# A change to a kernel

A Trainium2 kernel in raw Bass. Each change is traced through the code before it is run; then its result is given, and at the end why.

## The inputs

The reference program's inputs, by name, type and shape:

~~~text
x: float32 [625, 512]
src: int32 [10000]
dst: int32 [10000]
edge_attr_64: float32 [10000, 64]
edge_weight: float32 [10000]
node_vec1: float32 [625, 1]
L0_gnn_W_e: float32 [8, 512, 64]
L0_gnn_W_r: float32 [8, 512, 64]
L0_gnn_a: float32 [8, 320]
L0_ffn_w_gate: float32 [1408, 512]
L0_ffn_w_up: float32 [1408, 512]
L0_ffn_w_down: float32 [512, 1408]
L1_gnn_Wm: float32 [512, 256]
L1_gnn_bm: float32 [256]
L1_gnn_W1: float32 [512, 128]
L1_gnn_b1: float32 [128]
L1_gnn_gamma: float32 [128]
L1_gnn_beta: float32 [128]
L1_gnn_W2: float32 [128, 512]
L1_gnn_b2: float32 [512]
L1_ffn_gate_w: float32 [512, 8]
L1_ffn_W1: float32 [8, 512, 64]
L1_ffn_W2: float32 [8, 64, 512]
L1_ffn_W3: float32 [8, 512, 64]
L2_gnn_Ws: float32 [3, 576, 512]
L2_gnn_bs: float32 [3, 512]
L2_gnn_gammas: float32 [3, 512]
L2_gnn_betas: float32 [3, 512]
L2_ffn_Wg: float32 [512, 8]
L2_ffn_W1: float32 [8, 512, 64]
L2_ffn_b1: float32 [8, 64]
L2_ffn_W2: float32 [8, 64, 512]
L2_ffn_b2: float32 [8, 512]
L3_gnn_f_w1: float32 [64, 16]
L3_gnn_f_b1: float32 [16]
L3_gnn_f_w2: float32 [16, 16]
L3_gnn_f_b2: float32 [16]
L3_gnn_s1_w: float32 [4, 16, 512]
L3_gnn_s1_b: float32 [4, 512]
L3_gnn_b1_w: float32 [4, 16, 512]
L3_gnn_b1_b: float32 [4, 512]
L3_gnn_wq: float32 [4, 512, 512]
L3_gnn_bq: float32 [4, 512]
L3_gnn_wk: float32 [4, 512, 512]
L3_gnn_bk: float32 [4, 512]
L3_gnn_wv: float32 [4, 512, 512]
L3_gnn_bv: float32 [4, 512]
L3_gnn_wo: float32 [4, 512, 512]
L3_gnn_bo: float32 [4, 512]
L3_gnn_s2_w: float32 [4, 16, 512]
L3_gnn_s2_b: float32 [4, 512]
L3_gnn_b2_w: float32 [4, 16, 512]
L3_gnn_b2_b: float32 [4, 512]
L3_gnn_m_w1: float32 [4, 512, 512]
L3_gnn_m_b1: float32 [4, 512]
L3_gnn_m_w2: float32 [4, 512, 512]
L3_gnn_m_b2: float32 [4, 512]
L3_ffn_gate_w: float32 [8, 512]
L3_ffn_biases: float32 [8]
L3_ffn_w1: float32 [8, 512, 1024]
L3_ffn_w3: float32 [8, 512, 1024]
L3_ffn_w2: float32 [8, 1024, 512]
L3_ffn_sw1: float32 [512, 1024]
L3_ffn_sw3: float32 [512, 1024]
L3_ffn_sw2: float32 [1024, 512]
~~~

## The kernel

This version passes the check below. Parts that the changes do not touch are left out, as marked.

~~~python
from contextlib import ExitStack, contextmanager
import numpy as np
import concourse.bass as bass
from concourse import mybir
F32, F32R, BF16, I16, I32, U32 = (mybir.dt.float32, mybir.dt.float32r, mybir.dt.bfloat16,
                                  mybir.dt.int16, mybir.dt.int32, mybir.dt.uint32)
ALU, ACT, AX = mybir.AluOpType, mybir.ActivationFunctionType, mybir.AxisListType
N, E, D = 625, 10000, 512
P, NT = 125, 5
ET = E // P
GROUPS = ET // 4
CHUNKS = GROUPS // 2
PAIR_ROWS = 128 * 3053
K4 = D // 128
HEADS0, DH0 = 8, 64
# ... lines 16 to 19 left out
BANK = 512
# ... lines 21 to 23 left out
MARKS = ET // STEPS
# ... lines 25 to 41 left out
class Tally:
    def __init__(self, engine):
        self.engine, self.count, self.turn, self.per, self.base = engine, {}, None, {}, {}
    def add(self, sem, n=1):
        self.count[sem.name] = self.count.get(sem.name, 0) + n
        return self.now(sem)
    def now(self, sem):
        c = self.count.get(sem.name, 0)
        if self.turn is None:
            return c
        return self.turn * self.per.get(sem.name, 0) + c
# ... lines 53 to 55 left out
        self.turn, self.per, before = turn, per, dict(self.count)
# ... lines 57 to 63 left out
SLOT_LOADS = (0, 2, 6, 11, SLOTS_X)
# ... lines 65 to 81 left out
def groups_of(u):
    return ([(j, c, WIDTHS[u]) for j in range(2) for c in range(K4)]
            + [(2, c, D) for c in range(WIDTHS[u] // 128)])
# ... lines 85 to 115 left out
def bcast(row, at, n, parts):
    return row[bass.ds(at, n)].partition_broadcast(parts)
class Slot:
    def __init__(self, ap, filled, taken):
        self.ap, self.filled, self.taken = ap, filled, taken
class Slots:
    def __init__(self, slots, tally):
        self.slots, self.tally, self.turn = slots, tally, {"T": 0, "W": 0, "N": 0}
    def next(self, kind):
        s = self.slots[kind][self.turn[kind] % 2]
        self.turn[kind] += 1
        first = self.tally.turn is None and self.tally.count.get(s.filled.name, 0) == 0
        before = None if first else self.tally.now(s.filled)
        return s, self.tally.add(s.filled), before
    def skip(self, **kinds):
        for kind, n in kinds.items():
            for _ in range(n):
                self.next(kind)
    def align(self):
        self.turn = {"T": 0, "W": 0, "N": 0}
def program(nc, a, out, loops):
    ctx = ExitStack()
    def sb(name, shape, dt=F32):
        return ctx.enter_context(nc.sbuf_tensor(name, shape, dt))
    def passing(name, shape, dt=F32):
        with nc.sbuf_tensor(name, shape, dt) as t:
            return t
    def sem(name):
        return ctx.enter_context(nc.semaphore(name))
# ... lines 145 to 148 left out
    y_slots = nc.dram_tensor("y_slots", [ROWS_A_SLOT * SLOTS_X, D], F32, kind="Internal").ap()
# ... lines 150 to 156 stand in the diff
        CNT = CNT_ROWS[0:P, :, :]
        MASK_FLAT = sb("MASK", [P, NT * N + 1], BF16)
        MASK = MASK_FLAT[:, 0:NT * N].rearrange("p (a b) -> p a b", a=NT)
        CWP = MASK_FLAT[:, 0:4 * ET].rearrange("p (e c) -> p e c", c=4)
        G_ROWS = sb("G", [128, NT, N])
        G = G_ROWS[0:P, :, :]
# ... lines 163 to 168 stand in the diff
        PC = sb("PC", [128, 3 * K4 * BLOCKS])
# ... lines 170 to 172 left out
        ONES = sb("ONES", [128, 128])
# ... lines 174 to 188 left out
        SIDX = sb("SIDX", [128, ET], U32)
        FS_ROWS = sb("FS", [128, 9 * ET])
        FS = FS_ROWS[0:P, :].rearrange("p (r e) -> p r e", r=9)
# ... lines 192 to 204 stand in the diff
        WG = sb("WG", [128, 3, K4, 8])
        BI = sb("BI", [P, 8])
# ... lines 207 to 218 stand in the diff
            MODR = passing("MODR", [128, 2, D], F32R)
        ctx.enter_context(nc.sbuf_tensor("AR_rest", [128, PR_ + R_END], F32))
        def view(at, parts, *shape, dt=F32):
            n = 1
            for s in shape:
                n *= s
            words = n if dt in (F32, I32, U32) else (n + 1) // 2
            v = AR[0:parts, at:at + words]
            if dt != F32:
                v = v.bitcast(dt)[:, 0:n]
            if len(shape) == 1:
                return v
            names = "abc"[:len(shape)]
            return v.rearrange(f"p ({' '.join(names)}) -> p {' '.join(names)}",
                               **{k: s for k, s in zip(names[1:], shape[1:])})
# ... lines 234 to 241 left out
        HOT = [HOT0, HOT1]
# ... lines 243 to 250 left out
        Z = [WR[0:P, 0, 1, D * b:D * (b + 1)] for b in range(4)]
# ... lines 252 to 257 left out
        FIRST = WR[:, 0, 0, :]
        ERR = [FIRST[0:P, 256 * b:256 * (b + 1)].rearrange("p (a b) -> p a b", a=4) for b in range(2)]
        S1 = [FIRST[0:P, 512 + 256 * b:512 + 256 * (b + 1)].bitcast(BF16).rearrange(
            "p (a b) -> p a b", a=4) for b in range(PARTS)]
# ... lines 262 to 268 stand in the diff
        XGT = [MODW[:, b, :].rearrange("p (c n) -> p c n", c=K4) for b in range(2)]
        HTX = [MODW[:, 2 + b, :].rearrange("p (c n) -> p c n", c=K4) for b in range(2)]
        YO = [BR[:, b, :] for b in range(2)]
# ... lines 272 to 279 left out
        SEAT = FS_ROWS[0:P, 456:456 + 2 * NT]
# ... lines 281 to 292 stand in the diff
        HB = view(V_, P, NT, 128)
        HBT = view(V_ + 640, 128, N)
        GE = [[view(PT_ + 1250 + 512 * (2 * b + i), P, D) for i in range(2)] for b in range(2)]
        EMB = view(PT_, 64, N)
        EMN = view(PT_ + 625, 64, N)
        EMR = view(PT_ + 1250, 64, N)
        ZC = view(PT_ + 1875, 16, N)
# ... lines 300 to 308 stand in the diff
            return WR[:, s, j, :].rearrange("p (c n) -> p c n", c=K4)[:, :, 0:n]
        PS = ctx.enter_context(nc.psum_tensor("PS", [128, 8 * BANK], F32))
        slots = {}
        for kind, at, size in (("T", 0, BANK), ("W", 2 * BANK, 2 * BANK), ("N", 6 * BANK, BANK)):
# ... lines 313 to 319 stand in the diff
        loaded = [sem("weights_in_0"), sem("weights_in_1")]
# ... lines 321 to 327 left out
        uv_ready, hr_split = sem("uv_ready"), sem("hr_split")
        ids_in = [sem(f"edge_ids_in_{b}") for b in range(2)]
        apart_ready, from_ready, hot_built = sem("apart_ready"), sem("from_ready"), sem("hot_built")
        diff_filled, diff_taken, score_ready = sem("diff_filled"), sem("diff_taken"), sem("score_ready")
        weighed_ready = sem("weighed_ready")
        scattered = sem("scores_scattered")
# ... lines 334 to 338 left out
        graph_filled, graph_taken = sem("graph_filled"), sem("graph_taken")
# ... lines 340 to 346 stand in the diff
        bent_ready, slope_ready, bend_ready = sem("bent_ready"), sem("slope_ready"), sem("bend_ready")
# ... lines 348 to 350 left out
        weights_summed, prob_ready = sem("weights_summed"), sem("prob_ready")
        relu_ready = sem("relu_ready")
        last_prob_ready, bias_added = sem("last_prob_ready"), sem("bias_added")
        absw_ready, kept_ready, quant_ready = sem("absw_ready"), sem("kept_ready"), sem("quant_ready")
# ... lines 355 to 381 left out
        def loads(sp):
# ... lines 383 to 388 left out
            def load(mats):
                k = batch[0]
                batch[0] += 1
                if k >= 2:
                    sp.wait_ge(weights_used, k - 1)
                for dst, src in mats:
                    sp.dma_start(dst, src).then_inc(loaded[k % 2], 16)
                    landed[k % 2] += 16
            def mat(s, j, name, at=None):
                src = a[name] if at is None else a[name][at]
                return WR[:, s, j, :], src
# ... lines 400 to 410 left out
            for b in range(2):
                sp.dma_start(pair_sums[b].rearrange("(p q) c -> p (q c)", p=128)
                             .rearrange("p (a q) -> p a q", a=2),
                             FLAT[1].unsqueeze(1).broadcast_to([128, 2, 3053])).then_inc(sums_cleared, 16)
            edge_ids(0)
            edge_ids(1)
            sp.dma_start(pair_scores.rearrange("(p q) h -> p (q h)", p=128)
                         .rearrange("p (a q) -> p a q", a=8),
                         FLAT[0].unsqueeze(1).broadcast_to([128, 8, 3053])).then_inc(scores_cleared, 16)
            load([mat(1, 0, "gate", 0), mat(1, 1, "up", 0), mat(1, 2, "down", 0)])
            sp.wait_ge(hr_split, NT)
# ... lines 422 to 424 left out
            for g in range(4, GROUPS + 1):
                if g < GROUPS:
                    sp.wait_ge(edge_read, g - 3)
                    edge_rows(g)
                j = (g - 1) // 2
# ... lines 430 to 459 stand in the diff
                  (WR[:, 0, 2, 0:D], a["W2"])])
            load([mat(1, j, x) for j, x in enumerate(("e_W1", "e_W3", "e_W2"))])
            load([mat(0, j, "Wtop", j) for j in range(3)])
            load([(WR[0:64, 1, 0, 0:3 * D], a["Wbot"]), (WR[64:128, 1, 0, 0:3 * D], a["Wbot"]),
# ... lines 464 to 471 left out
            def mlp_rows(i):
# ... lines 473 to 475 left out
                sp.dma_start(BR[0:P, 2, :], bcast(a["brow"], i * 3 * D + 2 * D, D, P)).then_inc(br2_in, 16)
            sp.dma_start(EMN, bcast(a["noise"], 0, N, 64)).then_inc(noise_in, 16)
# ... lines 478 to 520 left out
            def slot_rows(b):
                lo, hi = SLOT_LOADS[b], SLOT_LOADS[b + 1]
# ... lines 523 to 538 left out
        def _(sp):
# ... lines 540 to 545 left out
        def _(pe):
            n = Tally("pe")
            psum = Slots(slots, n)
            mm = nc.tensor.matmul
            def fill(kind):
                s, _, before = psum.next(kind)
                if before is not None:
                    pe.wait_ge(s.taken, before)
                return s
# ... lines 555 to 568 left out
            def tile(t):
                return slice(P * t, P * (t + 1))
            def turn_y(ready):
                for t in range(NT):
                    s = fill("T")
                    if ready is not None:
                        pe.wait_ge(ready, n.add(ready))
                    for c in range(K4):
                        last = nc.tensor.transpose(s.ap[:, P * c:P * (c + 1)],
                                                   Y[0:P, t, 128 * c:128 * (c + 1)], ID[0:P, 0:P])
                    last.then_inc(s.filled, 1)
                all_taken("T")
            def transpose_y():
                turn_y(y_ready)
            def all_taken(kinds):
                for kind in kinds:
                    for s in slots[kind]:
                        pe.wait_ge(s.taken, n.now(s.filled))
# ... lines 587 to 641 left out
            pe.wait_ge(uv_ready, 1)
# ... lines 643 to 648 left out
            s = fill("W")
# ... lines 650 to 662 stand in the diff
                    mm(PS[0:128, at:at + size], ZB[:, 0:128], ZB[:, 0:size], start=True,
# ... lines 664 to 669 left out
            def difference(m):
                g, j = divmod(m, 4)
                if j == 0:
                    pe.wait_ge(hot_built, NT * (g + 1))
# ... lines 674 to 682 stand in the diff
# ... lines 683 to 692 left out
            pe.wait_ge(hr_split, NT)
            for m in range(ET + 4):
                if m == 4:
                    zero(ea)
                if m < ET:
                    difference(m)
                if m >= 4:
# ... lines 700 to 723 stand in the diff
            def turn_head(k):
                pe.wait_ge(weights_summed, k + 1)
                if k:
                    pe.wait_ge(heads_taken, k)
                for c in range(NT):
                    last = nc.tensor.transpose(TURNED[:, c, 0:P], SP0[k % 4][:, tile(c)], ID[0:P, 0:P])
# ... lines 730 to 735 stand in the diff
            for k in range(HEADS_ALL):
# ... lines 737 to 742 stand in the diff
                    o = fill("N")
# ... lines 744 to 753 left out
            pe.wait_ge(raw_taken, HEADS_ALL)
            pe.wait_ge(heads_taken, HEADS_ALL)
# ... lines 756 to 950 left out
            def gate(k):
# ... lines 952 to 960 left out
            def up(k):
# ... lines 962 to 975 left out
            def down(k):
# ... lines 977 to 979 left out
                n, rows = sum_of(k), rows_of(k)
# ... lines 981 to 995 left out
            def ranks():
# ... lines 997 to 999 left out
                at = 7 * BANK
# ... lines 1001 to 1029 left out
        def _(act):
# ... lines 1031 to 1033 left out
            def take(kind):
                s, k, _ = psum.next(kind)
                act.wait_ge(s.filled, k)
                return s
            def tile(t):
                return slice(P * t, P * (t + 1))
            for rows, name in ((SRC_ROWS, "src_p"), (DST_ROWS, "dst_p"), (WEIGHT_ROWS, "edge_weight")):
# ... lines 1041 to 1048 stand in the diff
                   .then_inc(small_in, 16)
            act.dma_start(BI[:, :], bcast(a["biases"], 0, 8, P)).then_inc(small_in, 16)
# ... lines 1051 to 1060 left out
            s, k, _ = psum.next("N")
            act.wait_ge(s.taken, k)
            fn(EXP_ROWS, WEIGHT_ROWS, ACT.Exp, bias=SM[0:ET, 3:4]).then_inc(exp_ready, 1)
            n.add(exp_ready)
            psum.skip(N=2)
# ... lines 1066 to 1087 stand in the diff
                    act.wait_ge(ids_in[g // 2 % 2], 32 * (g // 4 + 1))
                if q >= 4:
                    act.wait_ge(from_ready, q - 3)
                fn(APART[q % 4], IDB[g // 2 % 2][0:P, 0, 500 * (g % 2):500 * (g % 2 + 1)], ACT.Abs,
                   bias=NODE[:, 1, k:k + 1]).then_inc(apart_ready, 1)
            def from_hot(q):
                act.wait_ge(apart_ready, q + 1)
                if q >= 4:
                    act.wait_ge(hot_built, q - 3)
                fn(FROM[q % 4], APART[q % 4], ACT.Relu, bias=1.0, scale=-1.0).then_inc(from_ready, 1)
            def magnitude(m):
                if not 0 <= m < ET:
                    return
                act.wait_ge(diff_filled, m + 1)
                if m >= 4:
                    act.wait_ge(score_ready, m - 3)
                fn(Z[m % 4], DIFF[m % 4], ACT.Abs).then_inc(diff_taken, 1)
# ... lines 1105 to 1107 left out
            for g in range(GROUPS):
                b = g % 2
                m = 4 * (g - 1)
                for k in range(NT):
# ... lines 1112 to 1115 left out
                    if k == 0:
# ... lines 1117 to 1119 left out
                        fn(S1[g % PARTS][:, :, 0:64], ER[g % 4], ACT.Copy).then_inc(high_ready, 1)
                    if k == 2:
                        act.wait_ge(edge_read, g + 1)
                        fn(S1[g % PARTS][:, :, 64:128], ERR[b], ACT.Copy).then_inc(middle_ready, 1)
                    if k == 4:
                        act.wait_ge(last_ready, g + 1)
                        fn(S2[g % PARTS][:, :, 0:64], ERR[b], ACT.Copy).then_inc(low_ready, 1)
                    if k in (1, 3, 4):
                        magnitude(m + (1, 3, 4).index(k))
# ... lines 1129 to 1134 stand in the diff
            done = [0]
            def quantized(u, late=False):
                def magnitudes(k):
                    j, c, width = groups[k]
# ... lines 1139 to 1146 stand in the diff
                for k, (j, c, width) in enumerate(groups):
                    if late:
                        yield
# ... lines 1150 to 1156 stand in the diff
                    if k == len(groups) - 1:
                        done[0] += len(groups)
# ... lines 1159 to 1195 stand in the diff
                if k + 3 < HEADS_ALL:
# ... lines 1197 to 1207 stand in the diff
                pass
            psum.skip(N=NT)
            for s in slots["N"]:
                act.wait_ge(s.filled, n.now(s.filled))
            psum.align()
            def ffn_unit(chunks=K4, scaled=False, between=lambda: None):
# ... lines 1214 to 1222 left out
                if scaled:
                    for t in range(NT):
                        s = take("T")
                        fn(CT8[:, tile(t)], s.ap[0:8, 0:P], ACT.Copy).then_inc(s.taken, 1)
# ... lines 1227 to 1247 left out
            for t in range(NT):
                s, k, _ = psum.next("N")
# ... lines 1250 to 1265 left out
            for t in range(NT):
                s, k, _ = psum.next("N")
# ... lines 1268 to 1292 left out
            with act.Fori(0, BLOCKS) as i, n.loop(i, BLOCKS, loops, "block"):
# ... lines 1294 to 1297 left out
                for h in range(HEADS3):
                    psum.skip(W=1)
                    s = take("W")
                    fn(KT[:, h, :], s.ap[:, 0:N], ACT.Identity,
                       bias=PC[:, bass.ds(i * 12 + 4 + h, 1)]).then_inc(s.taken, 1)
# ... lines 1303 to 1329 left out
                for m in range(K4):
                    s = take("W")
                    fn(HT[:, m, :], s.ap[:, 0:N], ACT.Relu,
                       bias=PC[:, bass.ds(i * 12 + 8 + m, 1)]).then_inc(s.taken, 1)
# ... lines 1334 to 1371 left out
        def _(pool):
# ... lines 1373 to 1401 left out
            def put_scores(m):
                pool.wait_ge(score_ready, m + 1)
# ... lines 1404 to 1415 left out
            def signed(u):
# ... lines 1417 to 1434 stand in the diff
                    inverse_roots([t - 1])
                if k % 3 == 2 and k >= 5:
                    next(ahead, None)
# ... lines 1438 to 1502 left out
        def _(dve):
# ... lines 1504 to 1506 left out
            def take(kind):
                s, k, _ = psum.next(kind)
                dve.wait_ge(s.filled, k)
                return s
            def step(ins):
                ins.then_inc(vector_step, 1)
                dve.wait_ge(vector_step, n.add(vector_step))
# ... lines 1514 to 1519 left out
            def tile(t):
                return slice(P * t, P * (t + 1))
# ... lines 1522 to 1585 left out
            def mark(i):
# ... lines 1587 to 1595 left out
                at = slice(MARKS * i, MARKS * (i + 1))
# ... lines 1597 to 1599 left out
            def total(i):
                at = slice(MARKS * i, MARKS * (i + 1))
# ... lines 1602 to 1604 left out
                v.tensor_scalar(CW[0:P, at, 0], found[:, :, 0], 1.0, None, ALU.add).then_inc(s.taken, 1)
                dve.wait_ge(s.taken, n.now(s.filled))
                v.tensor_tensor(CW[0:P, at, 1], FS[:, 5, at], FS[:, 0, at], ALU.add).then_inc(totals_ready, 1)
            for i in range(STEPS):
# ... lines 1609 to 1612 left out
                    continue
# ... lines 1614 to 1626 stand in the diff
                                     AX.X, ALU.add))
# ... lines 1628 to 1630 left out
            v.tensor_tensor(UV[:, :, 0:8], part[0], part[1], ALU.subtract).then_inc(uv_ready, 1)
# ... lines 1632 to 1635 left out
            v.tensor_tensor(REST, s.ap[0:96, 0:N], VROW[:, :], ALU.subtract).then_inc(s.taken, 1)
            dve.wait_ge(s.taken, n.now(s.filled))
            v.tensor_copy(VROW[32:64, :], REST[32:64, :])
# ... lines 1639 to 1645 stand in the diff
                    dve.wait_ge(ids_in[g // 2 % 2], 32 * (g // 4 + 1))
                dve.wait_ge(from_ready, q + 1)
                v.scalar_tensor_tensor(
                    HOT[g % 2][0:P, k, :], IDB[g // 2 % 2][0:P, 1, 500 * (g % 2):500 * (g % 2 + 1)],
# ... lines 1650 to 1656 stand in the diff
                    dve.wait_ge(scattered, 16 * (m - SCORES_AHEAD + 1))
                v.tensor_reduce(TS[0:P, m % SCORES_AHEAD, :], Z[m % 4].rearrange("p (h d) -> p h d", d=DH0),
                                AX.X, ALU.add).then_inc(score_ready, 1)
# ... lines 1660 to 1687 left out
            dve.wait_ge(apart_ready, 1)
# ... lines 1689 to 1694 stand in the diff
                high_rest(g)
# ... lines 1696 to 1703 left out
# ... lines 1704 to 1725 stand in the diff
            def raw_scores(k):
                t, h = divmod(k, HEADS0)
                if h == 0:
                    dve.wait_ge(pairs_in[t % 2], 32 * (t // 2 + 1))
# ... lines 1730 to 1736 stand in the diff
            def shift(k):
                t, h = divmod(k, HEADS0)
                z = SH[:, t % 2, h, :]
                dve.wait_ge(raw_taken, k + 1)
# ... lines 1741 to 1744 left out
            def weighted(k):
                t, h = divmod(k, HEADS0)
                z = SP0[k % 4]
                dve.wait_ge(bend_ready, k + 1)
                dve.wait_ge(counted_ready, k + 1)
                v.tensor_tensor_reduce(out=z, in0=z, in1=BENT[k % 4], scale=1.0, scalar=0.0,
                                       op0=ALU.mult, op1=ALU.add, accum_out=HM[:, t % 2, 2, h:h + 1])\
                 .then_inc(weights_summed, 1)
            def add_heads(t):
                den = HM[:, t % 2, 3, :]
                dve.wait_ge(weights_summed, HEADS0 * (t + 1))
# ... lines 1756 to 1762 left out
                dve.wait_ge(s.taken, n.now(s.filled))
                step(v.tensor_tensor(X[0:P, t, :], X[0:P, t, :], y, ALU.add))
                stats(t, X[0:P, t, :])
# ... lines 1766 to 1771 stand in the diff
            weighted(0)
# ... lines 1773 to 1778 stand in the diff
                    weighted(k + 2)
                if k + 4 < NT * HEADS0:
# ... lines 1781 to 1787 stand in the diff
# ... lines 1788 to 1790 left out
            def ffn_unit(chunks=K4, scaled=None, scalar=None, after=None, between=lambda: None):
                for m in range(chunks):
                    s, k, _ = psum.next("W")
# ... lines 1794 to 1801 left out
                if scaled:
                    dve.wait_ge(b.taken, n.now(b.filled))
# ... lines 1804 to 2140 left out
def mat(w):
    return np.ascontiguousarray(w.reshape(K4, 128, -1).transpose(1, 0, 2)).reshape(128, -1)
# ... lines 2143 to 2219 left out
~~~

## The check

Each version is built for the chip and then run in the instruction-level simulator with its race detector on. The run must end, and the outputs must be finite and agree with the reference within bounds. A version can fail by a data race, a semaphore race, a deadlock, NaN or inf, wrong values, a read of memory that it has not written, or a refusal by the build. The simulator fills memory that was never written with NaN and refuses most reads of bytes that still belong to an earlier tile.

## Change 1, to the kernel above

~~~diff
--- before.py
+++ after.py
@@ -150,7 +150,10 @@
     with ctx:
         X = sb("X", [128, NT, D])
         Y = sb("Y", [128, NT, D])
-        XT = sb("XT", [128, K4, N])
+        HRT_LOW = passing("HRT_LOW", [128, 4, N + 1], F32R)
+        XT = sb("XT", [128, K4 * N + 4])[:, 0:K4 * N].rearrange("p (c n) -> p c n", c=K4)
+        with nc.sbuf_tensor("WR_left", [128, 2 * K4 * D], F32):
+            LEFT = passing("LEFT", [128, 2, 2, 4, P], F32R)
         WR = sb("WR", [128, 2, 3, K4 * D])
         XG = passing("XG", [128, SLOTS_X, D])
         CNT_ROWS = sb("CNT", [128, NT, N])
@@ -163,6 +166,8 @@
         EA1 = passing("EA1", [128, N])
         CONDR = sb("CONDR", [128, N], F32R)
         EA2 = sb("EA2", [128, N])
+        with nc.sbuf_tensor("MODW_high", [128, D], F32):
+            HRT_HIGH = passing("HRT_HIGH", [128, 4, N + 1], F32R)
         MODW = sb("MODW", [128, 4, D])
         BR = sb("BR", [128, 3, D])
         CS = sb("CS", [128, C_END])
@@ -192,13 +197,13 @@
         TS = sb("TS", [128, SCORES_AHEAD, HEADS0])
         CW = sb("CW", [128, ET, 2])
         NODE = sb("NODE", [P, 2, NT])
-        U8 = sb("U8", [P, NT, HEADS0])
+        U = sb("U", [P, NT, HEADS0])
         UP = sb("UP", [P, NT, HEADS0, 2])
         SH = sb("SH", [P, 2, HEADS0, 2])
         SLOPES = sb("SLOPES", [P, 2])
         BENT_SPARE = sb("BENT_SPARE", [P, N])
         VROW = sb("VROW", [96, N], BF16)
-        PRODUCT = sb("PRODUCT", [128, K4])
+        PRODUCT = sb("PRODUCT", [128, HEADS0])
         PICK = sb("PICK", [96, HEADS0], BF16)
         HM = sb("HM", [P, 2, 4, HEADS0])
         UV = sb("UV", [128, K4, 16])
@@ -207,12 +212,11 @@
         TWOS = sb("TWOS", [8, P])
         UVT = sb("UVT", [128, 3, 4 * HEADS0])
         HT_, XL_, PT_, KT_, V_, PR_ = 0, 2500, 5060, 8185, 10745, 13305
+        HR_ = 5072
         AR = passing("AR", [128, PR_ + R_END])
         HOT0 = passing("HOT0", [128, NT, 4 * P], F32R)
-        with nc.sbuf_tensor("AR_high", [128, 5072], F32):
-            HRH = passing("HRH", [128, NT, D], F32R)
-        with nc.sbuf_tensor("AR_low", [128, 7632], F32):
-            HRL = passing("HRL", [128, NT, D], F32R)
+        with nc.sbuf_tensor("AR_parts", [128, HR_], F32):
+            HR = passing("HR", [128, NT, HEADS0, 2, DH0], F32R)
         with nc.sbuf_tensor("AR_hot", [128, 10192], F32):
             HOT1 = passing("HOT1", [128, NT, 4 * P], F32R)
         with nc.sbuf_tensor("AR_blocks", [128, PR_ + NT * N], F32):
@@ -262,7 +266,12 @@
         S2 = [FIRST[0:P, 1280 + 132 * b:1280 + 132 * (b + 1)].bitcast(BF16).rearrange(
             "p (a b) -> p a b", a=4) for b in range(PARTS)]
         FLAT = [t[:, :, :].rearrange("p a b -> p (a b)")[:, 0:3053] for t in (CNT_ROWS, G_ROWS)]
-        SUMS_IN = [[view(12696 + 2500 * b + 1250 * j, P, N, 2) for j in range(2)] for b in range(2)]
+        SUMS_IN = [MODW[0:P, 1:4, :].rearrange("p a b -> p (a b)")[:, 0:2 * N].rearrange(
+            "p (q c) -> p q c", c=2), BR[0:P, :, :].rearrange("p a b -> p (a b)")[:, 0:2 * N].rearrange(
+            "p (q c) -> p q c", c=2)]
+        TWICE = BR[0:1, 1:3, :].rearrange("p a b -> p (a b)")
+        HRT = [r[:, h, :] for r in (HRT_LOW, HRT_HIGH) for h in range(4)]
+        SPREAD = WR[:, 0, 1, 0:1024].rearrange("p (h m) -> p h m", h=HEADS0)
         RING_W = [WR[:, 1 - h, j, :] for h in range(2) for j in range(3)] + [
             AR[:, K4 * D * r:K4 * D * (r + 1)] for r in range(RING - 6)]
         HID = [AR[:, K4 * D * (RING - 6) + D * b:K4 * D * (RING - 6) + D * (b + 1)] for b in range(2)]
@@ -281,12 +290,11 @@
         OWNER = FS_ROWS[:, 468:468 + SPARE]
         PIDX = ISRC[:, 0:2 * NT]
         WIDX = IDST_ROWS[:, 0:2 * SPARE].rearrange("p (u s) -> p u s", u=2)
-        TSC = [view(PT_ + 5000 * b, P, N * HEADS0) for b in range(2)]
+        TSC = [view(at, P, N * HEADS0) for at in (HR_ + 2 * NT * D, PT_)]
         BENT = [view(PT_ + 12250, P, N), BENT_SPARE[:, :]] + [
             MASK_FLAT[:, 1250 * b:1250 * (b + 1)].bitcast(F32) for b in range(2)]
-        SCALED = [view(PT_ + 11250 + 500 * b, 128, K4, P) for b in range(2)]
         SP0 = [view(HT_ + 625 * b, P, N) for b in range(4)]
-        PTS = [view(PT_ + 10000 + 625 * b, P, NT, P) for b in range(2)]
+        PTS = [view(HR_ + 2 * NT * D + 5000 + 625 * b, P, NT, P) for b in range(2)]
         SG = [view(PT_ + 625 * b, 128, N) for b in range(2)]
         ROW = [view(PT_ + 1250 + 512 * b, P, D) for b in range(2)]
         MF = view(KT_, P, NT, 256)
@@ -300,9 +308,11 @@
         COND4 = EA2
         CT8 = view(V_, 8, N)
         WTMP = view(HT_, 128, K4, D)
-        AW = [MODW[:, b, :] for b in range(2)]
-        SGN = [MODW[:, 2 + b, :] for b in range(2)]
-        SCL = [BR[:, 1 + b, :] for b in range(2)]
+        ROW0 = [FIRST[:, D * b:D * (b + 1)] for b in range(4)]
+        AW = [ROW0[0:2]] + 2 * [[MODW[:, b, :] for b in range(2)]]
+        SGN = [ROW0[2:4]] + 2 * [[MODW[:, 2 + b, :] for b in range(2)]]
+        SCL = [[WR[:, 0, 1, 1024 + D * b:1024 + D * (b + 1)] for b in range(2)]] + 2 * [
+            [BR[:, 1 + b, :] for b in range(2)]]
         ID = CS[:, C_ID:C_ID + 128]
         SEL = CS[0:8, C_SEL:C_SEL + D]
         def wm(s, j, n=D):
@@ -313,7 +323,7 @@
             slots[kind] = [Slot(PS[:, at + k * size:at + (k + 1) * size], sem(f"filled_{kind}{k}"),
                                 sem(f"taken_{kind}{k}")) for k in range(2)]
         DIFF = [PS[0:P, BANK * b:BANK * b + D] for b in (0, 1, 6, 7)]
-        RAW = PS[0:P, 2 * BANK:2 * BANK + N]
+        RAW = PS[0:P, 2 * BANK:2 * BANK + N + 1]
         TURNED = PS[0:P, 4 * BANK:4 * BANK + 640].rearrange("p (c n) -> p c n", c=NT)
         x_in, consts_in, index_in, arow_in, small_in = map(sem, (
             "x_in", "consts_in", "index_in", "arow_in", "small_in"))
@@ -340,7 +350,7 @@
         high_ready, middle_ready, low_ready = sem("high_ready"), sem("middle_ready"), sem("low_ready")
         last_ready = sem("last_ready")
         edge_read = sem("edge_read")
-        sums_in = [sem("pair_sums_in_0"), sem("pair_sums_in_1")]
+        sums_in = sem("pair_sums_in")
         sums_merged = sem("sums_merged")
         pairs_in = [sem("pair_scores_in_0"), sem("pair_scores_in_1")]
         scaled_ready, raw_filled, raw_taken = sem("scaled_ready"), sem("raw_filled"), sem("raw_taken")
@@ -430,30 +440,31 @@
                 if g % 2 and 2 <= j < CHUNKS:
                     sp.wait_ge(hot_built, 5 * 2 * (j - 1))
                     edge_ids(j)
-            sp.wait_ge(hot_built, 5 * GROUPS)
             for b in range(2):
                 sp.wait_ge(sums_scattered[b], 16 * ET // 2)
             for t in range(NT):
-                if t >= 2:
-                    sp.wait_ge(sums_merged, t - 1)
+                if t:
+                    sp.wait_ge(sums_merged, t)
                 for b in range(2):
                     for lo, hi in zip(WIDE_ROWS, WIDE_ROWS[1:]):
-                        sp.dma_start(SUMS_IN[t % 2][b][lo:hi].rearrange("p q c -> p (q c)"),
+                        sp.dma_start(SUMS_IN[b][lo:hi].rearrange("p q c -> p (q c)"),
                                      pair_sums[b][N * (P * t + lo):N * (P * t + hi), :].rearrange(
-                                         "(p q) c -> p (q c)", q=N)).then_inc(sums_in[t % 2], 16)
+                                         "(p q) c -> p (q c)", q=N)).then_inc(sums_in, 16)
             def scores_of(t):
                 for lo, hi in zip(WIDE_ROWS, WIDE_ROWS[1:]):
                     sp.dma_start(TSC[t % 2][lo:hi], pair_scores[N * (P * t + lo):N * (P * t + hi), :].rearrange(
                         "(p q) h -> p (q h)", q=N)).then_inc(pairs_in[t % 2], 16)
+            sp.wait_ge(diff_filled, ET)
             sp.wait_ge(scattered, 16 * ET)
+            scores_of(0)
             sp.wait_ge(graph_taken, 1)
-            scores_of(0)
-            sp.wait_ge(sums_merged, NT)
             scores_of(1)
-            load([mat(0, 0, "gate", 1), mat(0, 1, "up", 1), mat(0, 2, "down", 1)])
             for t in range(2, NT):
                 sp.wait_ge(raw_taken, HEADS0 * (t - 1))
                 scores_of(t)
+            sp.wait_ge(raw_filled, HEADS0 * NT)
+            sp.wait_ge(quant_ready, len(groups_of(0)))
+            load([mat(0, 0, "gate", 1), mat(0, 1, "up", 1), mat(0, 2, "down", 1)])
             load([mat(1, 0, "gate", 2), mat(1, 1, "up", 2), mat(1, 2, "down", 2)])
             sp.dma_start(ROWS, bcast(a["rows"], 0, R_END, P)).then_inc(rows_in, 16)
             load([(WR[:, 0, 0, 0:K4 * 256], a["Wm"]), (WR[:, 0, 1, 0:K4 * 128], a["W1"]),
@@ -650,13 +661,12 @@
             wide(s, 96, K4, lambda k: V3[:, k, :], lambda k: XT[:, k, :])
             weights_done()
             s = fill("N")
-            pe.wait_ge(arow_in, 32)
-            for c in range(K4):
-                last = mm(s.ap[:, c:c + 1], MODW[0:1, 3, 128 * c:128 * (c + 1)], ONES[0:1, 0:1],
+            pe.wait_ge(arow_in, 80)
+            for h in range(HEADS0):
+                last = mm(s.ap[:, h:h + 1], TWICE[:, 128 * h:128 * (h + 1)], ONES[0:1, 0:1],
                           start=True, stop=True)
             last.then_inc(s.filled, 1)
             all_taken("N")
-            turn_y(None)
             ea = [(2 * BANK, MAIN), (3 * BANK, TAIL), (4 * BANK, MAIN), (5 * BANK, TAIL)]
             def zero(banks):
                 for at, size in banks:
@@ -674,9 +684,9 @@
                 if m >= 4:
                     pe.wait_ge(diff_taken, m - 3)
                 for k in range(NT):
-                    for half in (HRH, HRL):
-                        last = mm(DIFF[m % 4], HOT[g % 2][0:P, k, tile(j)], half[0:P, k, :],
-                                  start=(k == 0 and half is HRH), stop=(k == NT - 1 and half is HRL))
+                    for b in range(2):
+                        last = mm(DIFF[m % 4], HOT[g % 2][0:P, k, tile(j)], HR[0:P, k, :, b, :],
+                                  start=(k == 0 and b == 0), stop=(k == NT - 1 and b == 1))
                 last.then_inc(diff_filled, 1)
             def edge_sums(e):
                 g, j = divmod(e, 4)
@@ -700,24 +710,47 @@
                     edge_sums(m - 4)
             close(ea)
             pe.wait_ge(diff_taken, ET)
+            for t in range(NT):
+                for q in range(2):
+                    s = fill("T")
+                    for h in range(4 * q, 4 * q + 4):
+                        last = nc.tensor.transpose(s.ap[:, P * (h % 4):P * (h % 4 + 1)],
+                                                   HR[0:P, t, h, :, :].rearrange("p b d -> p (b d)").bitcast(F32), ID[0:P, 0:P])
+                    last.then_inc(s.filled, 1)
+            all_taken("T")
             pe.wait_ge(graph_taken, 1)
             def quantized(u):
                 for k, (j, c, width) in enumerate(groups_of(u)):
                     g = fill("T")
                     pe.wait_ge(absw_ready, n.add(absw_ready))
-                    mm(g.ap[:, 0:width], ONES[:, :], AW[k % 2][:, 0:width], start=True, stop=True)\
+                    mm(g.ap[:, 0:width], ONES[:, :], AW[u][k % 2][:, 0:width], start=True, stop=True)\
                         .then_inc(g.filled, 1)
                     yield
+            left_at = []
+            def left(u):
+                if u == 0:
+                    pe.wait_ge(uv_ready, 3)
+                if u >= 2 * NT:
+                    return
+                t, q = divmod(u, 2)
+                s = fill("T")
+                for h in range(4):
+                    last = mm(s.ap[:, P * h:P * (h + 1)], SPREAD[:, 4 * q + h, :],
+                              HRT[4 * q + h][:, tile(t)].bitcast(F32), start=True, stop=True)
+                last.then_inc(s.filled, 1)
+                left_at.append((s, n.now(s.filled)))
             def raw(k):
-                t, h = divmod(k, HEADS0)
+                u, h = divmod(k, 4)
                 if h == 0:
-                    pe.wait_ge(scaled_ready, t + 1)
+                    s, at = left_at[u]
+                    pe.wait_ge(s.taken, at)
                 if k:
                     pe.wait_ge(raw_taken, k)
-                half = slice(DH0 * (h % 2), DH0 * (h % 2 + 1))
+                h = k % HEADS0
                 for c0, c1 in ((0, MAIN), (MAIN, N)):
-                    mm(RAW[:, c0:c1], SCALED[t % 2][half, h // 2, :], XT[half, h // 2, c0:c1],
-                       start=True, stop=False)
+                    for b in range(2):
+                        mm(RAW[:, c0:(c1 + 1) // 2 * 2], LEFT[:, u % 2, b, h % 4, :],
+                           HRT[h][:, c0:(c1 + 1) // 2 * 2], start=(b == 0), stop=False)
                     last = mm(RAW[:, c0:c1], PICK[:, h:h + 1].broadcast_to([96, P]), VROW[:, c0:c1],
                               start=False, stop=True)
                 last.then_inc(raw_filled, 1)
@@ -730,6 +763,8 @@
                 last.then_inc(heads_turned, 1)
             HEADS_ALL = NT * HEADS0
             ahead = quantized(0)
+            left(0)
+            left(1)
             for k in range(4):
                 raw(k)
             turn_head(0)
@@ -737,6 +772,8 @@
                 h = k % HEADS0
                 if k + 4 < HEADS_ALL:
                     raw(k + 4)
+                if k % 4 == 1:
+                    left((k + 7) // 4)
                 if k + 1 < HEADS_ALL:
                     turn_head(k + 1)
                 if h == 0:
@@ -1041,8 +1078,12 @@
                 act.dma_start(rows, a[name].rearrange("p e -> (p e)").rearrange("(m q) -> m q", q=P))\
                    .then_inc(index_in, 16)
             act.dma_start(IDST[:, :], a["dst_p"].bitcast(U32)).then_inc(index_in, 16)
-            act.dma_start(MODW[:, :, :], bcast(a["arow"], 0, 4 * D, 128).rearrange(
-                "p (a b) -> p a b", a=4)).then_inc(arow_in, 16)
+            act.dma_start(MODW[:, 1:3, :], bcast(a["arow"], 0, 2 * D, 128).rearrange(
+                "p (a b) -> p a b", a=2)).then_inc(arow_in, 16)
+            act.dma_start(MODW[:, 0, :], bcast(a["arow"], 2 * D, D, 128)).then_inc(arow_in, 16)
+            for b in range(2):
+                act.dma_start(TWICE.rearrange("p (h b d) -> p h b d", h=HEADS0, b=2)[:, :, b, :],
+                              bcast(a["arow"], 3 * D, D, 1).rearrange("p (h d) -> p h d", d=DH0))                   .then_inc(arow_in, 16)
             act.dma_start(BR[:, 0, :], bcast(a["arow"], 4 * D, D, 128)).then_inc(arow_in, 16)
             for j in range(3):
                 act.dma_start(WG[:, j], a[f"gate_{j}"].rearrange("p (c n) -> p c n", c=K4))\
@@ -1066,22 +1107,17 @@
             transpose_y()
             for t in range(NT):
                 s = take("N")
-                fn(HRH[0:P, t, :], s.ap[0:P, :], ACT.Copy)
+                fn(HR[0:P, t, :, 0, :], s.ap[0:P, :].rearrange("p (h d) -> p h d", d=DH0), ACT.Copy)
                 fn(Y[0:P, t, :], s.ap[0:P, :], ACT.Copy).then_inc(s.taken, 1)
             for t in range(NT):
                 s = take("N")
                 fn(HE[:, t, :], s.ap[0:P, :], ACT.Copy).then_inc(s.taken, 1)
             psum.skip(T=ET // 4, W=STEPS + 1)
             s = take("N")
-            fn(U8[:, :, :], s.ap[0:P, 0:8 * NT].rearrange("p (t h) -> p t h", t=NT), ACT.Copy, scale=0.8)\
+            fn(U[:, :, :], s.ap[0:P, 0:8 * NT].rearrange("p (t h) -> p t h", t=NT), ACT.Copy)\
                 .then_inc(s.taken, 1)
             s = take("N")
-            fn(PRODUCT[:, :], s.ap[:, 0:K4], ACT.Copy).then_inc(s.taken, 1)
-            act.wait_ge(s.taken, n.now(s.filled))
-            for t in range(NT):
-                s = take("T")
-                fn(XT[:, :, tile(t)], s.ap[:, 0:4 * P].rearrange("p (c n) -> p c n", c=K4), ACT.Copy)\
-                    .then_inc(s.taken, 1)
+            fn(PRODUCT[:, :], s.ap[:, 0:HEADS0], ACT.Copy).then_inc(s.taken, 1)
             def apart(q):
                 g, k = divmod(q, NT)
                 if k == 0 and g % 2 == 0:
@@ -1129,6 +1165,14 @@
                 magnitude(m + 3)
             for m in range(ET - 4, ET):
                 magnitude(m)
+            act.wait_ge(sums_merged, NT)
+            for t in range(NT):
+                for rows in (HRT_LOW, HRT_HIGH):
+                    s = take("T")
+                    if t == 0:
+                        fn(rows[:, :, N:N + 1], s.ap[:, 0:4].unsqueeze(2), ACT.Copy, scale=0.0)
+                    fn(rows[:, :, tile(t)], s.ap[:, 0:4 * P].rearrange("p (h n) -> p h n", h=4), ACT.Copy)\
+                        .then_inc(s.taken, 1)
             act.wait_ge(graph_filled, 1)
             fn(EA1[:, :], PS[:, 2 * BANK:2 * BANK + N], ACT.Copy)
             fn(EA2[0:65, :], PS[0:65, 4 * BANK:4 * BANK + N], ACT.Copy).then_inc(graph_taken, 1)
@@ -1139,8 +1183,8 @@
                     if done[0] + k >= 2:
                         act.wait_ge(quant_ready, done[0] + k - 1)
                     w = wm((u + 1) % 2, j)[:, c, 0:width]
-                    fn(AW[k % 2][:, 0:width], w, ACT.Abs).then_inc(absw_ready, 1)
-                    fn(SGN[k % 2][:, 0:width], w, ACT.Sign)
+                    fn(AW[u][k % 2][:, 0:width], w, ACT.Abs).then_inc(absw_ready, 1)
+                    fn(SGN[u][k % 2][:, 0:width], w, ACT.Sign)
                 groups = groups_of(u)
                 act.wait_ge(loaded[(u + 1) % 2], n.now(loaded[(u + 1) % 2]) + 48)
                 magnitudes(0)
@@ -1150,7 +1194,7 @@
                     elif k + 1 < len(groups):
                         magnitudes(k + 1)
                     s = take("T")
-                    fn(SCL[k % 2][:, 0:width], s.ap[:, 0:width], ACT.Copy, bias=1e-5, scale=1.0 / 128)\
+                    fn(SCL[u][k % 2][:, 0:width], s.ap[:, 0:width], ACT.Copy, bias=1e-5, scale=1.0 / 128)\
                         .then_inc(s.taken, 1)
                     if late and k + 1 < len(groups):
                         magnitudes(k + 1)
@@ -1159,37 +1203,31 @@
                     if not late:
                         yield
             n.add(loaded[0], 32)
-            def scaled(t):
-                if t == 0:
-                    act.wait_ge(sums_merged, NT)
-                if t >= 2:
-                    act.wait_ge(raw_filled, HEADS0 * (t - 1))
-                for c in range(K4):
-                    last = fn(SCALED[t % 2][:, c, :], XT[:, c, tile(t)], ACT.Copy, scale=PRODUCT[:, c:c + 1])
-                last.then_inc(scaled_ready, 1)
-            def bent(k):
-                t, h = divmod(k, HEADS0)
-                act.wait_ge(raw_taken, k + 1)
-                if k >= 4:
-                    act.wait_ge(weights_summed, k - 3)
-                fn(BENT[k % 4], SP0[k % 4], ACT.Relu, bias=U8[:, t, h:h + 1], scale=0.8)\
-                    .then_inc(bent_ready, 1)
+            def left(u):
+                if u >= 2 * NT:
+                    return
+                s = take("T")
+                if u == 0:
+                    act.wait_ge(hot_built, NT * GROUPS)
+                if u >= 2:
+                    act.wait_ge(raw_filled, 4 * (u - 1))
+                fn(LEFT[:, u % 2, 0, :, :], s.ap[:, 0:4 * P].rearrange("p (h n) -> p h n", h=4), ACT.Copy)\
+                    .then_inc(scaled_ready, 1)
             def exp_scores(k):
                 t, h = divmod(k, HEADS0)
                 act.wait_ge(negmax_ready, n.add(negmax_ready))
                 act.wait_ge(bent_ready, k + 1)
                 fn(SP0[k % 4], SP0[k % 4], ACT.Exp, bias=SH[:, t % 2, h, 0:1], scale=0.2).then_inc(slope_ready, 1)
-                fn(BENT[k % 4], BENT[k % 4], ACT.Exp, bias=SH[:, t % 2, h, 1:2]).then_inc(bend_ready, 1)
+                fn(BENT[k % 4], BENT[k % 4], ACT.Exp, bias=SH[:, t % 2, h, 1:2], scale=0.8).then_inc(bend_ready, 1)
             def turned_head(k):
                 act.wait_ge(heads_turned, k + 1)
                 fn(PTS[k % 2], TURNED[:, :, 0:P], ACT.Copy).then_inc(heads_taken, 1)
             HEADS_ALL = NT * HEADS0
-            scaled(0)
-            scaled(1)
-            for k in range(4):
-                bent(k)
-                if k:
-                    exp_scores(k - 1)
+            left(0)
+            left(1)
+            for k in range(3):
+                exp_scores(k)
+            act.wait_ge(uv_ready, 3)
             ahead = quantized(0, late=True)
             turned_head(0)
             for k in range(HEADS_ALL):
@@ -1197,11 +1235,8 @@
                     exp_scores(k + 3)
                 if k + 1 < HEADS_ALL:
                     turned_head(k + 1)
-                if k + 4 < HEADS_ALL:
-                    bent(k + 4)
-                t, h = divmod(k, HEADS0)
-                if h == 0 and 1 <= t < NT - 1:
-                    scaled(t + 1)
+                if k % 4 == 2:
+                    left((k + 6) // 4)
                 if k == 2 or (k % 3 == 0 and k):
                     next(ahead, None)
             for _ in ahead:
@@ -1417,18 +1452,29 @@
                 for k, (j, c, width) in enumerate(groups_of(u)):
                     w = wm((u + 1) % 2, j)[:, c, 0:width]
                     pool.wait_ge(kept_ready, n.add(kept_ready))
-                    g.tensor_tensor(w, SCL[k % 2][:, 0:width], SGN[k % 2][:, 0:width], ALU.mult)\
+                    g.tensor_tensor(w, SCL[u][k % 2][:, 0:width], SGN[u][k % 2][:, 0:width], ALU.mult)\
                      .then_inc(quant_ready, 1)
                     yield
+            def bent(k):
+                t, h = divmod(k, HEADS0)
+                pool.wait_ge(raw_taken, k + 1)
+                if k >= 4:
+                    pool.wait_ge(weights_summed, k - 3)
+                g.tensor_scalar(BENT[k % 4], SP0[k % 4], U[:, t, h:h + 1], 0.0, ALU.add, ALU.max)\
+                 .then_inc(bent_ready, 1)
             def counted(k):
                 pool.wait_ge(slope_ready, k + 1)
                 g.tensor_tensor(SP0[k % 4], SP0[k % 4], CNT[:, k // HEADS0, :], ALU.mult).then_inc(counted_ready, 1)
             pool.wait_ge(sums_merged, NT)
             ahead = signed(0)
-            for k in range(3):
-                counted(k)
+            for k in range(4):
+                bent(k)
+                if k:
+                    counted(k - 1)
             for k in range(NT * HEADS0):
                 t, h = divmod(k, HEADS0)
+                if k + 4 < NT * HEADS0:
+                    bent(k + 4)
                 if k + 3 < NT * HEADS0:
                     counted(k + 3)
                 if h == 2 and t:
@@ -1614,13 +1660,13 @@
                 t = i - NT
                 s, k, _ = psum.next("N")
                 dve.wait_ge(s.taken, k)
-                v.tensor_tensor(HRL[0:P, t, :], Y[0:P, t, :], HRH[0:P, t, :].bitcast(F32), ALU.subtract)\
-                 .then_inc(hr_split, 1)
+                v.tensor_tensor(HR[0:P, t, :, 1, :], Y[0:P, t, :].rearrange("p (h d) -> p h d", d=DH0),
+                                HR[0:P, t, :, 0, :].bitcast(F32), ALU.subtract).then_inc(hr_split, 1)
             total(STEPS - 1)
             psum.skip(N=NT)
-            dve.wait_ge(arow_in, 32)
+            dve.wait_ge(arow_in, 80)
             dve.wait_ge(loaded[0], 32)
-            for k, (w, r) in enumerate(((0, MODW[:, 0, :]), (1, BR[:, 0, :]), (0, MODW[:, 1, :]))):
+            for k, (w, r) in enumerate(((0, MODW[:, 1, :]), (1, BR[:, 0, :]), (0, MODW[:, 2, :]))):
                 step(v.tensor_tensor(WTMP, wm(0, w), r.unsqueeze(1).broadcast_to([128, K4, D]),
                                      ALU.mult))
                 step(v.tensor_reduce(UVT[:, k, :], WTMP.rearrange("p c (h d) -> p (c h) d", d=DH0),
@@ -1639,7 +1685,6 @@
             step(v.tensor_copy(VROW[64:96, :], REST[64:96, :]))
             step(v.tensor_tensor(REST[64:96, :], REST[64:96, :], VROW[64:96, :], ALU.subtract))
             v.tensor_copy(VROW[64:96, :], REST[64:96, :])
-            psum.skip(T=NT)
             def hot(q):
                 g, k = divmod(q, NT)
                 if k == 0 and g % 2 == 0:
@@ -1650,7 +1695,7 @@
                     NODE[:, 0, k:k + 1], FROM[q % 4], ALU.is_equal, ALU.subtract).then_inc(hot_built, 1)
             def weighed(m):
                 dve.wait_ge(diff_taken, m + 1)
-                v.tensor_tensor(Z[m % 4], Z[m % 4], MODW[0:P, 2, :], ALU.mult).then_inc(weighed_ready, 1)
+                v.tensor_tensor(Z[m % 4], Z[m % 4], MODW[0:P, 0, :], ALU.mult).then_inc(weighed_ready, 1)
             def scored(m):
                 dve.wait_ge(weighed_ready, m + 1)
                 if m >= SCORES_AHEAD:
@@ -1689,6 +1734,13 @@
             for b in range(PARTS):
                 v.memset(S2[b][:, :, 64:65], 1.0)
             v.memset(ZB, 0.0)
+            def merge(t):
+                if not 0 <= t < NT:
+                    return
+                dve.wait_ge(sums_in, 64 * (t + 1))
+                one, two = SUMS_IN
+                v.tensor_tensor(CNT[:, t, :], one[:, :, 0], two[:, :, 0], ALU.add)
+                v.tensor_tensor(G[:, t, :], one[:, :, 1], two[:, :, 1], ALU.add).then_inc(sums_merged, 1)
             for g in range(GROUPS + 1):
                 m = 4 * (g - 1)
                 hots(g, (0, 1))
@@ -1704,22 +1756,33 @@
                 onehot(m + 2)
                 tile_scores(m + 3)
                 onehot(m + 3)
+                merge(g - (GROUPS + 1 - NT))
             tile_scores(ET)
-            for t in range(NT):
-                dve.wait_ge(sums_in[t % 2], 64 * (t // 2 + 1))
-                one, two = SUMS_IN[t % 2]
-                v.tensor_tensor(CNT[:, t, :], one[:, :, 0], two[:, :, 0], ALU.add)
-                v.tensor_tensor(G[:, t, :], one[:, :, 1], two[:, :, 1], ALU.add).then_inc(sums_merged, 1)
-            dve.wait_ge(sums_merged, NT)
+            dve.wait_ge(score_ready, ET)
             v.memset(SLOPES[:, 0:1], -0.2)
             v.memset(SLOPES[:, 1:2], -0.8)
             v.memset(UP[:, :, :, 0:1], 0.0)
-            step(v.tensor_scalar(UP[:, :, :, 1], U8[:, :, :], -1.0, None, ALU.mult))
+            step(v.tensor_scalar(UP[:, :, :, 1], U[:, :, :], -0.8, None, ALU.mult))
+            for lo in (0, DH0):
+                rows = slice(lo, lo + DH0)
+                v.tensor_tensor(
+                    SPREAD[rows, :, :].rearrange("p h (b d) -> p h b d", b=2),
+                    ID[rows, rows].unsqueeze(1).unsqueeze(1).broadcast_to([DH0, HEADS0, 2, DH0]),
+                    PRODUCT[rows, :].unsqueeze(2).unsqueeze(3).broadcast_to([DH0, HEADS0, 2, DH0]),
+                    ALU.mult).then_inc(uv_ready, 1)
+            psum.skip(T=2 * NT)
+            def left(u):
+                if u >= 2 * NT:
+                    return
+                s, _, _ = psum.next("T")
+                dve.wait_ge(scaled_ready, u + 1)
+                v.tensor_tensor(LEFT[:, u % 2, 1, :, :], s.ap[:, 0:4 * P].rearrange("p (h n) -> p h n", h=4),
+                                LEFT[:, u % 2, 0, :, :].bitcast(F32), ALU.subtract).then_inc(s.taken, 1)
             def quantized(u):
                 for k, (j, c, width) in enumerate(groups_of(u)):
                     s = psum.next("T")
                     dve.wait_ge(s[0].taken, s[1])
-                    w, z = AW[k % 2][:, 0:width], SCL[k % 2][:, 0:width]
+                    w, z = AW[u][k % 2][:, 0:width], SCL[u][k % 2][:, 0:width]
                     step(v.scalar_tensor_tensor(w, w, 2.0, z, ALU.mult, ALU.is_gt))
                     v.tensor_tensor(z, z, w, ALU.mult).then_inc(kept_ready, 1)
                     yield
@@ -1730,7 +1793,7 @@
                 dve.wait_ge(raw_filled, k + 1)
                 if k >= 4:
                     dve.wait_ge(heads_turned, k - 3)
-                v.tensor_tensor_reduce(out=SP0[k % 4], in0=RAW,
+                v.tensor_tensor_reduce(out=SP0[k % 4], in0=RAW[:, 0:N],
                                        in1=TSC[t % 2].rearrange("p (d h) -> p d h", h=HEADS0)[:, :, h],
                                        scale=1.0, scalar=-1.0e28, op0=ALU.add, op1=ALU.max,
                                        accum_out=HM[:, t % 2, 0, h:h + 1]).then_inc(raw_taken, 1)
@@ -1766,6 +1829,8 @@
                 if t:
                     norm_y(t - 1)
             ahead = quantized(0)
+            left(0)
+            left(1)
             for k in range(4):
                 raw_scores(k)
                 shift(k)
@@ -1773,6 +1838,8 @@
             weighted(1)
             for k in range(NT * HEADS0):
                 t, h = divmod(k, HEADS0)
+                if k % 4 == 3:
+                    left((k + 5) // 4)
                 if k + 4 < NT * HEADS0:
                     raw_scores(k + 4)
                 if k + 2 < NT * HEADS0:
@@ -1781,7 +1848,7 @@
                     shift(k + 4)
                 if h == 2 and t:
                     add_heads(t - 1)
-                if k % 3 == 2 and k >= 5:
+                if k % 3 == 1 and k >= 4:
                     next(ahead, None)
             for _ in ahead:
                 pass
~~~

### Trace

1. Hunks in diff order.
- New overlays: HRT_LOW on XT (2504 words), LEFT on WR from word 4096, HRT_HIGH on MODW from row 1. XT grows by 4 words, PRODUCT by 4; U8 becomes U.
- HRH/HRL become the interleaved HR at AR 5072.
- SUMS_IN moves to MODW rows 1..3 and BR; TWICE and SPREAD are new; TSC, PTS, AW, SGN and SCL move; SCALED goes; RAW gains a column; sums_in becomes one semaphore.
- SP: the wait on hot_built 5*GROUPS goes, sums loads become serial, scores_of(0) comes earlier, and the slot-0 load later.
- PE: PRODUCT from TWICE, `turn_y(None)` removed, ten HR transposes added, new left/raw.
- ACT: five arow DMAs, HR split, HRT copies, left; bent leaves. Pool: bent arrives.
- DVE: merge inside the group loop, SPREAD, left, quantized cadence 3k+1.

2. Overlay sizes. HRT_LOW is 4*626 = 2504 words and XT is 4*625+4 = 2504. HRT_HIGH starts at 512 and ends at 3016, inside MODW+BR = 2048+1536 = 3584. LEFT is 2*2*4*125 = 2000 words, so 4096..6096, inside WR[:,0,2]. HR is 5*8*2*64 = 5120 words, 5072..10192, the bytes of the old halves. TSC[0] is 10192..15192, PTS 15192..16442, TSC[1] 5060..10060, BENT[0] 17310..17935. No two of these that live together overlap.

3. arow. DMAs on arow_in: two MODW, two TWICE, one BR = 5*16 = 80; both waits say 80. The row map moves consistently: UVT uses MODW[1], BR[0], MODW[2] = arow 0, 4, 1 as before; weighed uses MODW[0] = arow 2. TWICE is (h b d), so matmul h gives PRODUCT[(b,d),h] = a[h,d].

4. Sums loads. Does SUMS_IN overwrite live rows? MODW[1:4] and BR are read in the UVT steps and by the TWICE matmuls, before the edge phase; weighed reads only row 0. Each t sends 2 tables times the WIDE_ROWS pieces; the old wait of 64 per t fits, and `sp.wait_ge(sums_merged, t)` stands before each reload. With t=0, 2, 4 the DVE waits are 64, 192, 320. One load is in flight per wait, so no increment of a later t can fill an earlier wait.

5. merge placement. g runs 0..20 and merge(g-16) runs at g = 16..20. Can it hang? SP must leave its g loop: its last waits are edge_read 16 and hot_built 80, which need DVE groups through about 15. Then it waits `sums_scattered[b]` at 640 each. The Pool lines that issue those scatters are left out; if they needed scores of group 19 there would be a cycle. The printed lines do not show that dependence. CNT is also the source for clearing the score table; the scored() waits on scattered precede g=16, so that read is over.

6. TSC[0] before graph_taken. It covers HOT1 (10192..12692). `sp.wait_ge(diff_filled, ET)` means PE has finished reading HOT and DVE building it. Above 12696 the old SUMS_IN also landed without waiting for the edge sums. TSC[1] covers HR; it waits for graph_taken, which ACT raises after the HRT copies, hence after PE's transposes.

7. HRT. PE fills ten T slots; ACT takes ten, t by t, low then high, the order of q=0,1. The pad column is 0.0 times finite PSUM, so 0. ACT first waits sums_merged NT, which frees MODW/BR. `all_taken("T")` precedes PE's reads of HRT.

8. SPREAD and LEFT. SPREAD sits on Z0/Z1, SCL[0] on Z2/Z3. DVE waits score_ready ET before writing SPREAD; ACT waits `uv_ready, 3` before quantized, PE before left(0). Count: 1 early plus 2 = 3. The SPREAD operands are SBUF with equal start partitions, 0 or 64. LEFT on WR[:,0,2] is written after hot_built NT*GROUPS. AW/SGN on FIRST follow graph_filled, so S1/S2 are read out.

9. Arithmetic. SPREAD maps (b,d) to both b', giving a*(hi+lo) in both halves; LEFT hi and lo against HRT hi and lo sum to the full product. Bent: max(z+u,0) with Exp scale 0.8 equals the old form, and UP uses -0.8. Scales agree.

10. RAW. Bank 2 takes 0:512, bank 3 takes 512:626 as 114 columns. Column 625 is outside the PICK matmul, but raw_scores reads 0:N only. start clears each bank once per k, and each region lies in its own bank, so nothing is lost.

11. T-slot order. ACT: left(u) at k=4u-6, group g at 3g+3 (the first `next` at k=2 only does magnitudes(0)). DVE: left at 4u-5, group at 3g+4. Ties at ACT k=6 and DVE k=7 both put left(3) before group 1. PE: left at 4u-7, so the same order needs groups at 3g+2 after left; that line is left out. The one-step stagger of the DVE change (from 3k+2 to 3k+1) fits such a PE cadence. Last left: u=9 at PE 29, ACT 30, DVE 31; u=10 and 11 return in all three.

12. LEFT reuse. ACT's left(u) waits raw_filled 4(u-1): for u=2, four raws done, so LEFT[0] is free; DVE's half follows scaled_ready. PE's raw waits s.taken at the count of its own fill, raised by DVE after both halves. For u=9 the wait is 32, raised at PE iteration 27, before PE's left(9) at 29.

13. Pool bent. It waits raw_taken k+1 and weights_summed k-3, and exp_scores waits bent_ready before overwriting SP0. A cycle? At Pool iteration k, bent(k+4) needs weighted(k), which DVE runs in iteration k-2; weighted(k+2) needs counted(k+2) from Pool iteration k-1, which needs only weighted(k-1). This closes. Operands are SBUF, as the Trainium skill's GPSIMD page requires, since that engine has no PSUM access.

14. Late slot-0 load. It overwrites AW[0], SGN[0], SCL[0], SPREAD and LEFT after raw_filled 40 and quant_ready for every group, so each reader is done. Units 1 and 2 use MODW/BR only later, after PE's last raw.

15. Removed ACT wait on PRODUCT: its readers on DVE come after long chains through from_ready, raised by later ACT work in the strict FIFO the skill states for that engine; score_ready ET lies after diff_taken from the same engine.

16. Forecast. No printed line fails. The riskiest new access is HRT_HIGH over the SUMS_IN bytes, closed by `act.wait_ge(sums_merged, NT)`. Remaining doubt is the unseen Pool order of the sums scatters and PE's unseen cadence, either of which would give a hang or a mismatch. A pass is the likelier end.

Verdict before the run: it passes the check (chance of passing: 69 in 100).

### Result

The version passed the check. It also gave the right result on a Trainium2 chip.

## Why change 1 passed

A near version failed with a data race:

~~~text
RaceCondition: Single-core race (core 0)
WRITE(AR) without proper synchronization with prior op READ(HR) which is PE instruction #1427, but this WRITE is only synchronized with PE instructions through #1368. The current op is SDMA packets on HWDGE queue of SP (qSPDynamicHW) engines 0,1,2,3,4,5,6,7,8,9,10,11,12,13,14,15 (#91 on engine 0).
Prior Instruction I-2141 :  PE Matmult out=[dt.float32@PS_set+250:[[4096, 128], [1, 125]]] in=[dt.float32@CS_set:[[777, 125], [1, 125]], dt.float32@HR_set+4864:[[5120, 125], [1, 128]]] start_tensor_calc=True stop_tensor_calc=True is_transpose=True tile_size=(128, 128) tile_position=(0, 0) 
[cut]
~~~

From that version to this one:

~~~diff
--- before.py
+++ after.py
@@ -291,9 +291,9 @@
         PIDX = ISRC[:, 0:2 * NT]
         WIDX = IDST_ROWS[:, 0:2 * SPARE].rearrange("p (u s) -> p u s", u=2)
-        TSC = [view(PT_ + 5000 * (1 - b), P, N * HEADS0) for b in range(2)]
+        TSC = [view(at, P, N * HEADS0) for at in (HR_ + 2 * NT * D, PT_)]
         BENT = [view(PT_ + 12250, P, N), BENT_SPARE[:, :]] + [
             MASK_FLAT[:, 1250 * b:1250 * (b + 1)].bitcast(F32) for b in range(2)]
         SP0 = [view(HT_ + 625 * b, P, N) for b in range(4)]
-        PTS = [view(PT_ + 10000 + 625 * b, P, NT, P) for b in range(2)]
+        PTS = [view(HR_ + 2 * NT * D + 5000 + 625 * b, P, NT, P) for b in range(2)]
         SG = [view(PT_ + 625 * b, 128, N) for b in range(2)]
         ROW = [view(PT_ + 1250 + 512 * b, P, D) for b in range(2)]
~~~

The place that could most easily break is the first score load, because `scores_of(0)` now runs before `graph_taken`. It waits `sp.wait_ge(diff_filled, ET)` and `scattered`. Neither covers the HR transposes, which PE issues after the last difference matmul.

HR occupies AR words 5072 to 10192. `TSC = [view(at, P, N * HEADS0) for at in (HR_ + 2 * NT * D, PT_)]` starts TSC[0] at 5072 + 5120 = 10192, exactly where HR ends. TSC[1], 5060 to 10060, does overlap HR, but its load follows `sp.wait_ge(graph_taken, 1)`. ACT raises that after taking all ten transposed slots.

In the near version TSC[0] began at 5060 + 5000 = 10060, so its load covered HR offsets 4988 to 5120. The message names a PE transpose reading `HR_set+4864`, 128 words (t = 4, h = 6), which shares offsets 4988 to 4991. The SP load was ordered with PE only through #1368, and the read is #1427.

The rule comes from the message and the code: a DMA write into aliased bytes must follow an earlier reader on another engine by a semaphore. Moving TSC[0] past HR removes the shared bytes.

The trace in hindsight. The forecast was right. Step 2 decided it: HR 5072 to 10192, TSC[0] 10192 to 15192. Step 6 gave the TSC[1] wait.

Step 1 miscounts in "ten HR transposes added": the code adds forty, four in each of ten T slots.

Step 13 is false in "which needs only weighted(k-1)": `counted` also waits `slope_ready`, hence ACT's `exp_scores`, and `bent` waits `raw_taken`.

Step 15 leaned on FIFO; firmer is PE's `all_taken("N")` after the PRODUCT matmuls, before the differences.

Steps 5 and 11 rested on left-out lines, the Pool scatters and PE's quantized cadence. The pass settles those doubts of a hang or mismatch for this version. Step 16 named HRT_HIGH as riskiest; the near run shows the TSC[0] and HR border instead.

To carry over. When a load into an aliased buffer is moved ahead of a wait, recount the word range of the buffer against every neighbour still read after the remaining waits, down to a few words at the border.
